# A change to a kernel

A Trainium2 kernel in raw Bass. Each change is traced through the code before it is run; then its result is given, and at the end why.

## The inputs

From the reference program:

~~~python
kernel_name = 'mk_conv_seq_d1_conv_nchw192_552333'
_drawn_inputs = setup_inputs
def setup_inputs(seed: int = 0):
    np.random.seed(seed)
    _w = jnp.asarray
    def _rec_inputs():
        import jax
        import jax.numpy as jnp
        _gk = jax.random.key(seed)
        x = -4.65e-05 + 0.9999 * jax.random.normal(jax.random.fold_in(_gk, 1), (4, 192, 256, 256), jnp.float32)
        return x
    x = _rec_inputs()
    def _L0_conv_setup():
        import jax, jax.numpy as jnp
        import numpy as np
        DIM = 192
        K = 3
        RED = 4
        B, H, W = (4, 256, 256)
        EPS = 1e-05
        def _make_mask():
            m = np.ones((DIM, 1, K, K), np.float32)
            m[:, :, K // 2, K // 2:] = 0.0
            m[:, :, K // 2 + 1:] = 0.0
            return jnp.asarray(m)
        MASK = _make_mask()
        key = jax.random.key(seed)
        ks = jax.random.split(key, 4)
        r = DIM // RED
        return {'x': jax.random.normal(ks[0], (B, DIM, H, W), jnp.float32), 'w1': jax.random.normal(ks[1], (r, DIM), jnp.float32) * 0.05, 'gamma': jnp.ones((r,), jnp.float32), 'beta': jnp.zeros((r,), jnp.float32), 'running_mean': jnp.zeros((r,), jnp.float32), 'running_var': jnp.ones((r,), jnp.float32), 'w2': jax.random.normal(ks[2], (DIM * K * K, r), jnp.float32) * 0.05, 'b2': jnp.zeros((DIM * K * K,), jnp.float32), 'bias': jnp.zeros((DIM,), jnp.float32)}
    _L0_conv_all = _L0_conv_setup()
    _L0_conv_in = {k: v for k, v in _L0_conv_all.items() if k in ('w1', 'gamma', 'beta', 'running_mean', 'running_var', 'w2', 'b2', 'bias', )}
    del _L0_conv_all
    return {
        "x": x,
        "L0_conv_w1": _L0_conv_in["w1"],
        "L0_conv_gamma": _L0_conv_in["gamma"],
        "L0_conv_beta": _L0_conv_in["beta"],
        "L0_conv_running_mean": _L0_conv_in["running_mean"],
        "L0_conv_running_var": _L0_conv_in["running_var"],
        "L0_conv_w2": _L0_conv_in["w2"],
        "L0_conv_b2": _L0_conv_in["b2"],
        "L0_conv_bias": _L0_conv_in["bias"],
    }
def setup_inputs(seed=0):
    import zlib
    import numpy as np
    out = dict(_drawn_inputs(seed))
    spreads = {'L0_conv_gamma': (1.0, 0.2),
     'L0_conv_beta': (0.0, 0.1),
     'L0_conv_running_mean': (0.0, 0.1),
     'L0_conv_running_var': (1.0, 0.6),
     'L0_conv_b2': (0.0, 0.1),
     'L0_conv_bias': (0.0, 0.1)}
    factors = {'L0_conv_w1': 8.0}
    for name, (base, spread) in spreads.items():
        noise = np.random.default_rng([zlib.crc32(name.encode()), seed]).standard_normal(out[name].shape)
        drawn = base * np.exp(spread * noise) if base else spread * noise
        out[name] = jnp.asarray(drawn.astype(out[name].dtype))
    for name, factor in factors.items():
        out[name] = (out[name] * factor).astype(out[name].dtype)
    return out
~~~

## The kernel

This version passes the check below.

~~~python
from contextlib import ExitStack
import numpy as np
import concourse.bass as bass
from concourse import mybir
F32 = mybir.dt.float32
ALU = mybir.AluOpType
ACT = mybir.ActivationFunctionType
B, C, H, W = 4, 192, 256, 256
HID = C // 4
TAPS = 4
EPS = 1e-5
P = 128
CG = 64
GPB = C // CG
TPG = 16
TPB = GPB * TPG
ROWS = 8
FREE = ROWS * W
RA = 4
AF = RA * W
PE_TAPS = (1, 0, 2)
MATS = 5
NT = B * TPB
S = 24
LEAD = 4
KEEP = S - LEAD
OTHERS = TPB - KEEP
PASS = 8
OUT = 3
BUSY = TPB - LEAD
BANK = 512
HI = 64
KH = GPB * TAPS // 2
PARTS = ((0, TAPS), (TAPS, KH), (KH, GPB * TAPS))
assert TPB % S == 0 and (OTHERS - LEAD) % PASS == 0 and PASS == 2 * LEAD
def ring(m):
    return (KEEP + (m if m < LEAD else (m - LEAD) % PASS)) % S
def order(pb, kind, m):
    return pb * TPB + (m if kind == "pass" else OTHERS + m)
def steps():
    before, at = [], [[] for _ in range(NT)]
    before += [("pass", 0, m) for m in range(OTHERS)] + [("keep", 0, r) for r in range(KEEP)]
    before += [("pass", 1, m) for m in range(LEAD)]
    for b in range(B):
        if b < B - 1:
            todo = [("pass", b + 1, m) for m in range(LEAD, OTHERS)] + [("again", b, j) for j in range(OTHERS)]
            todo += [("keep", b + 1, r) for r in range(KEEP)]
            for i in range(BUSY):
                at[b * TPB + i] += todo[len(todo) * i // BUSY:len(todo) * (i + 1) // BUSY]
            nxt = [("pass", b + 2, m) if b + 2 < B else ("again", b + 1, m) for m in range(LEAD)]
            for k in range(LEAD):
                at[b * TPB + BUSY + k].append(nxt[k])
        else:
            for j in range(LEAD, OTHERS):
                at[b * TPB + j - LEAD].append(("again", b, j))
    return before, at
BEFORE, LOADS = steps()
LAG = 2
LATE = 3
def slot_of(load):
    kind, b, m = load
    return ring(m) if kind == "pass" else m if kind == "keep" else (KEEP + m) % S
def counts():
    n, out = [0] * S, {}
    for load in BEFORE + [x for at in LOADS for x in at]:
        s = slot_of(load)
        n[s] += 16
        out[load] = (s, n[s])
    return out
LANDS = counts()
def pools():
    at = [[] for _ in range(NT + LAG)]
    for n, loads in enumerate(LOADS):
        for x in loads:
            kind, b, m = x
            if kind == "pass":
                at[n + LAG if n % TPB < BUSY else n // TPB * TPB + TPB].append(x)
            elif kind == "keep":
                at[(b - 1) * TPB + min(S + m + LATE, TPB - 1)].append(x)
    for k, x in enumerate(BEFORE[TPB:]):
        at[k // 2].insert(k % 2, x)
    return at
POOLS = pools()
def conv_kernel(nc, x, w1, gamma, beta, mean, var, w2, b2, bias, out):
    x_g = x.rearrange("b (g c) (h r) w -> (b g) (c h) (r w)", c=CG, h=2)
    out_g = out.rearrange("b (g c) (h r) w -> (b g) (c h) (r w)", c=CG, h=2)
    x_rows = x.rearrange("b (g c) (h r) w -> (b g) h r c w", c=CG, h=2)
    with ExitStack() as ctx:
        def sb(name, shape, dt=F32):
            return ctx.enter_context(nc.sbuf_tensor(name, shape, dt))
        def sem(name):
            return ctx.enter_context(nc.semaphore(name))
        slots = sb("slots", [P, S * FREE])
        outs = sb("outs", [P, OUT * FREE])
        halo = sb("halo", [P, W])
        mats = sb("mats", [P, MATS, P])
        w1_sb = sb("w1_sb", [P, GPB, HID])
        w2_sb = sb("w2_sb", [HI + HID + 1, KH, P])
        bias_sb = sb("bias_sb", [P, GPB])
        sums = sb("sums", [P, GPB, TPG])
        group_sums = sb("group_sums", [P, GPB])
        taps = sb("taps", [P, 2, GPB * TAPS])
        bn = sb("bn", [HI + HID, 8])
        h_sb = sb("h_sb", [HI + HID + 1, 1])
        GAMMA, BETA, MEAN, VAR, ROOT, RSTD, VAR_EPS, SHIFT = (bn[:, i:i + 1] for i in range(8))
        conv_ps = [ctx.enter_context(nc.psum_tensor(f"conv_ps{i}", [P, AF], F32)) for i in range(2)]
        hid_ps = ctx.enter_context(nc.psum_tensor("hid_ps", [P, BANK], F32))
        taps_ps = [ctx.enter_context(nc.psum_tensor(f"taps_ps{i}", [P, BANK], F32)) for i in range(3)]
        landed = [sem(f"landed{i}") for i in range(S)]
        stored = [sem(f"stored{i}") for i in range(OUT)]
        const_in = sem("const_in")
        halo_in = sem("halo_in")
        cleared = sem("cleared")
        ones_set = sem("ones_set")
        bn_set = sem("bn_set")
        pooled = sem("pooled")
        summed = sem("summed")
        hid_full = sem("hid_full")
        h_set = sem("h_set")
        taps_full = sem("taps_full")
        taps_set = sem("taps_set")
        mats_built = sem("mats_built")
        started = sem("started")
        first_tap_done = sem("first_tap_done")
        edge_done = sem("edge_done")
        ps_full = sem("ps_full")
        b_tap1 = sem("b_tap1")
        b_tap0 = sem("b_tap0")
        b_done = sem("b_done")
        done = sem("done")
        def slot(s):
            return slots[:, s * FREE:(s + 1) * FREE]
        def x_dram(b, i):
            return x_g[b * GPB + i // TPG][:, (i % TPG) * FREE:(i % TPG + 1) * FREE]
        def xt(n):
            return slot(n % TPB % S)
        def rows(t, lo, hi, c0=0, c1=W):
            return t.rearrange("p (r w) -> p r w", w=W)[:, lo:hi, c0:c1]
        def out_buf(n):
            return outs[:, n % OUT * FREE:(n % OUT + 1) * FREE]
        def tap(n, k):
            b, g = n // TPB, n % TPB // TPG
            return taps[:, b % 2, g * TAPS + k:g * TAPS + k + 1]
        def conv_load(n):
            b, i = n // TPB, n % TPB
            return LANDS["keep", b, i] if i < KEEP else LANDS["again", b, i - KEEP]
        def above(n):
            if n % TPG == 0:
                return halo[:, :]
            return xt(n - 1)[:, (ROWS - 1) * W:] if n % TPB % S == 0 else None
        block = ctx.enter_context(nc.Block())
        @block.sync
        def _(sp):
            def freed(m):
                sp.wait_ge(done, m + 1)
                if m % TPG < TPG - 1:
                    sp.wait_ge(edge_done, m + 2)
            def load(what):
                kind, b, m = what
                s, _ = LANDS[what]
                if kind == "pass":
                    if m < LEAD:
                        if b == 1:
                            sp.wait_ge(pooled, order(0, "pass", OTHERS - PASS + m) + 1)
                        elif b > 1:
                            freed((b - 1) * TPB - LEAD + m)
                    elif m < 2 * LEAD:
                        sp.wait_ge(pooled, order(b, "pass", m - LEAD) + 1)
                    elif m < 3 * LEAD:
                        if b:
                            freed((b - 1) * TPB + m - 2 * LEAD)
                    else:
                        sp.wait_ge(pooled, order(b, "pass", m - PASS) + 1)
                    i = KEEP + m
                elif kind == "keep":
                    if b:
                        freed((b - 1) * TPB + S + m)
                    elif m < LEAD:
                        sp.wait_ge(pooled, order(0, "pass", OTHERS - LEAD + m) + 1)
                    i = m
                else:
                    i = KEEP + m
                    if m < PASS and b < B - 1:
                        sp.wait_ge(pooled, order(b + 1, "pass", OTHERS - PASS + m) + 1)
                    else:
                        freed(b * TPB + i - S)
                sp.dma_start(slot(s), x_dram(b, i)).then_inc(landed[s], 16)
            def load_halo(g):
                if g:
                    sp.wait_ge(edge_done, (g - 1) * TPG + 1)
                else:
                    sp.wait_ge(cleared, 2)
                sp.dma_start(halo[1:P:2, :], x_rows[g][0, P - 1]).then_inc(halo_in, 16)
            for k, what in enumerate(BEFORE):
                load(what)
                if k == LEAD - 1:
                    sp.dma_start(w1_sb[:, :, :], w1).then_inc(const_in, 16)
                    for j, lo in enumerate((0, HI)):
                        sp.dma_start(w2_sb[lo:lo + HID, :, :], w2[j]).then_inc(const_in, 16)
                        sp.dma_start(w2_sb[lo + HID:lo + HID + 1, :, :], b2[j]).then_inc(const_in, 16)
                    sp.wait_ge(cleared, 2)
                    for lo in (0, HI):
                        for i, v in enumerate((gamma, beta, mean, var)):
                            sp.dma_start(bn[lo:lo + HID, i:i + 1], v.rearrange("(r a) -> r a", a=1))\
                              .then_inc(const_in, 16)
                    sp.dma_start(bias_sb[:, :], bias).then_inc(const_in, 16)
                    load_halo(0)
            for n in range(NT):
                for what in LOADS[n]:
                    load(what)
                if n % TPG == 4 and n // TPG + 1 < B * GPB:
                    load_halo(n // TPG + 1)
            for k in range(OUT):
                sp.wait_ge(stored[k], 32 * len(range(k, NT, OUT)))
        CONSTS = 16 * 14
        TAPS_SET = 3
        @block.gpsimd
        def _(gp):
            gp.memset(halo[:, :], 0.0).then_inc(cleared, 1)
            gp.memset(bn[:, :], 1.0).then_inc(cleared, 1)
            gp.memset(h_sb[:, :], 1.0).then_inc(ones_set, 1)
            for gg in range(B * GPB):
                b, g = gg // GPB, gg % GPB
                gp.wait_ge(taps_set, TAPS_SET * b + (1 if g == 0 else TAPS_SET))
                for j, k in enumerate(PE_TAPS):
                    m = 3 * gg + j
                    if m >= MATS:
                        if j < 2:
                            gp.wait_ge(ps_full, (gg - 1) * TPG)
                        else:
                            gp.wait_ge(first_tap_done, gg * TPG)
                    w = taps[:, b % 2, g * TAPS + k:g * TAPS + k + 1]
                    gp.affine_select(out=mats[:, m % MATS, :], in_=w.to_broadcast([P, P]),
                                     compare_op=ALU.is_equal, fill=0.0, base=0, pattern=[[-1, P]],
                                     channel_multiplier=1).then_inc(mats_built, 1)
        @block.scalar
        def _(act):
            def pool(what):
                kind, b, m = what
                s, lands = LANDS[what]
                i = KEEP + m if kind == "pass" else m
                act.wait_ge(landed[s], lands)
                act.activation(slot(s), slot(s), ACT.Copy, accum_out=sums[:, i // TPG, i % TPG:i % TPG + 1])\
                   .then_inc(pooled, 1)
            def store(n):
                i = n % TPG
                act.wait_ge(b_done, n + 1)
                act.dma_start(out_g[n // TPG][:, i * FREE + AF:(i + 1) * FREE], out_buf(n)[:, AF:])\
                   .then_inc(stored[n % OUT], 16)
                act.wait_ge(done, n + 1)
                act.dma_start(out_g[n // TPG][:, i * FREE:i * FREE + AF], out_buf(n)[:, 0:AF])\
                   .then_inc(stored[n % OUT], 16)
            def hidden(b):
                act.wait_ge(hid_full, b + 1)
                for lo in (0, HI):
                    act.activation(h_sb[lo:lo + HID, :], hid_ps[lo:lo + HID, 0:1], ACT.Relu,
                                   scale=GAMMA[lo:lo + HID, :], bias=SHIFT[lo:lo + HID, :]).then_inc(h_set, 1)
            def set_taps(b, part):
                lo, hi = PARTS[part]
                act.wait_ge(taps_full, 3 * b + part + 1)
                act.activation(taps[:, b % 2, lo:hi], taps_ps[part][:, 0:hi - lo], ACT.Copy).then_inc(taps_set, 1)
            def start(n):
                b, t, g = n // TPB, n % TPG, n % TPB // TPG
                s, lands = conv_load(n)
                act.wait_ge(landed[s], lands)
                if n >= OUT:
                    act.wait_ge(stored[n % OUT], 32 * (n // OUT))
                if t == 0:
                    act.wait_ge(taps_set, TAPS_SET * b + (1 if g == 0 else TAPS_SET))
                o = out_buf(n)
                act.activation(rows(o, 0, ROWS, 0, 1), bias_sb[:, g:g + 1].to_broadcast([P, ROWS]), ACT.Copy)
                act.activation(rows(o, 0, ROWS, 1, W), rows(xt(n), 0, ROWS, 0, W - 1), ACT.Identity, scale=tap(n, 3),
                               bias=bias_sb[:, g:g + 1]).then_inc(started, 1)
            first = BEFORE[:TPB]
            for what in first[:LEAD]:
                pool(what)
            act.wait_ge(bn_set, 1)
            act.activation(ROOT, VAR_EPS, ACT.Sqrt).then_inc(bn_set, 1)
            for what in first[LEAD:]:
                pool(what)
            act.wait_ge(bn_set, 11)
            act.wait_ge(ones_set, 1)
            hidden(0)
            set_taps(0, 0)
            start(0)
            for n in range(NT):
                b, i = n // TPB, n % TPB
                last_of_batch = i == TPB - 1
                if i == 0:
                    set_taps(b, 1)
                    set_taps(b, 2)
                if not last_of_batch:
                    start(n + 1)
                for what in POOLS[n]:
                    pool(what)
                if last_of_batch and n < NT - 1:
                    hidden(b + 1)
                    store(n)
                    set_taps(b + 1, 0)
                    start(n + 1)
                else:
                    store(n)
        @block.tensor
        def _(pe):
            def mm(out_ap, lhsT, rhs, start, stop):
                return nc.tensor.matmul(out_ap, lhsT, rhs, start=start, stop=stop)
            def net(b):
                pe.wait_ge(summed, b + 1)
                for lo in (0, HI):
                    for g in range(GPB):
                        last = mm(hid_ps[lo:lo + HID, 0:1], w1_sb[:, g, :], group_sums[:, g:g + 1],
                                  g == 0, g == GPB - 1)
                last.then_inc(hid_full, 1)
                for part, (first, end) in enumerate(PARTS):
                    lo = first // KH * HI
                    pe.wait_ge(h_set, 2 * b + (2 if lo else 1))
                    if b:
                        pe.wait_ge(taps_set, TAPS_SET * (b - 1) + part + 1)
                    for k in range(first, end):
                        last = mm(taps_ps[part][:, k - first:k - first + 1], w2_sb[lo:lo + HID + 1, k % KH, :],
                                  h_sb[lo:lo + HID + 1, :], True, True)
                    last.then_inc(taps_full, 1)
            pe.wait_ge(const_in, CONSTS)
            pe.wait_ge(pooled, TPB - 5)
            for _ in range(16):
                mm(hid_ps[0:HID, 0:GPB * HID], w1_sb[:, 0, :], w1_sb[:, :, :], True, True)
            net(0)
            for n in range(NT):
                b, i = n // TPB, n % TPB
                gg, t = n // TPG, n % TPG
                ps, x_n = conv_ps[n % 2], xt(n)
                s, lands = conv_load(n)
                d = [mats[:, (3 * gg + j) % MATS, :] for j in range(3)]
                if t == 0:
                    pe.wait_ge(halo_in, 16 * (gg + 1))
                pe.wait_ge(landed[s], lands)
                if n >= 2:
                    pe.wait_ge(done, n - 1)
                up = above(n)
                def taps_above(r, xr, ks):
                    nr = xr.shape[1] // W
                    for k in ks:
                        if k == 0:
                            last = mm(ps[:, r * W:(r + nr) * W], d[0], xr, True, False)
                        elif k == 1:
                            last = mm(rows(ps, r, r + nr, 1, W), d[1], rows(xr, 0, nr, 0, W - 1), False, False)
                        else:
                            last = mm(rows(ps, r, r + nr, 0, W - 1), d[2], rows(xr, 0, nr, 1, W), False, True)
                    return last
                if t == 0:
                    pe.wait_ge(mats_built, 3 * gg + 3)
                if up is not None:
                    taps_above(0, up, (0, 1, 2)).then_inc(edge_done, 1)
                    taps_above(1, x_n[:, 0:W], (0, 1, 2))
                    taps_above(2, x_n[:, W:3 * W], (0,)).then_inc(first_tap_done, 1)
                    taps_above(2, x_n[:, W:3 * W], (1, 2)).then_inc(ps_full, 1)
                else:
                    lo = s * FREE - W
                    taps_above(0, slots[:, lo:lo + 2 * W], (0,))
                    taps_above(2, x_n[:, W:3 * W], (0,)).then_inc(first_tap_done, 1)
                    taps_above(0, slots[:, lo:lo + 2 * W], (1, 2)).then_inc(edge_done, 1)
                    taps_above(2, x_n[:, W:3 * W], (1, 2)).then_inc(ps_full, 1)
                if i == TPB - 1 and n < NT - 1:
                    net(b + 1)
        @block.vector
        def _(dve):
            V = nc.vector
            dve.wait_ge(const_in, CONSTS)
            V.tensor_scalar(VAR_EPS, VAR, EPS, None, ALU.add).then_inc(bn_set, 1)
            dve.wait_ge(bn_set, 2)
            V.reciprocal(RSTD, ROOT).then_inc(bn_set, 1)
            dve.wait_ge(bn_set, 3)
            V.tensor_tensor(ROOT, RSTD, RSTD, ALU.mult).then_inc(bn_set, 1)
            dve.wait_ge(bn_set, 4)
            V.tensor_tensor(ROOT, ROOT, VAR_EPS, ALU.mult).then_inc(bn_set, 1)
            dve.wait_ge(bn_set, 5)
            V.tensor_scalar(ROOT, ROOT, -0.5, 1.5, ALU.mult, ALU.add).then_inc(bn_set, 1)
            dve.wait_ge(bn_set, 6)
            V.tensor_tensor(RSTD, RSTD, ROOT, ALU.mult).then_inc(bn_set, 1)
            dve.wait_ge(bn_set, 7)
            V.tensor_tensor(GAMMA, GAMMA, RSTD, ALU.mult).then_inc(bn_set, 1)
            dve.wait_ge(bn_set, 8)
            V.tensor_tensor(SHIFT, MEAN, GAMMA, ALU.mult).then_inc(bn_set, 1)
            dve.wait_ge(bn_set, 9)
            V.tensor_tensor(SHIFT, BETA, SHIFT, ALU.subtract).then_inc(bn_set, 1)
            dve.wait_ge(bn_set, 10)
            V.tensor_scalar(GAMMA, GAMMA, 1.0 / (H * W), None, ALU.mult).then_inc(bn_set, 1)
            def sum_groups(b):
                dve.wait_ge(pooled, (b + 1) * TPB)
                V.tensor_reduce(group_sums[:, :], sums[:, :, :], mybir.AxisListType.X, ALU.add).then_inc(summed, 1)
            def add_tap(o, xr, n, k):
                return V.scalar_tensor_tensor(o, xr, tap(n, k), o, ALU.mult, ALU.add)
            sum_groups(0)
            for n in range(NT):
                ob, ps, x_n = out_buf(n), conv_ps[n % 2], xt(n)
                dve.wait_ge(started, n + 1)
                add_tap(ob[:, AF:], x_n[:, AF - W:FREE - W], n, 1).then_inc(b_tap1, 1)
                dve.wait_ge(b_tap1, n + 1)
                add_tap(rows(ob, RA, ROWS, 1, W), rows(x_n, RA - 1, ROWS - 1, 0, W - 1), n, 0).then_inc(b_tap0, 1)
                dve.wait_ge(b_tap0, n + 1)
                add_tap(rows(ob, RA, ROWS, 0, W - 1), rows(x_n, RA - 1, ROWS - 1, 1, W), n, 2).then_inc(b_done, 1)
                if n % TPB == TPB - 1 and n < NT - 1:
                    sum_groups(n // TPB + 1)
                dve.wait_ge(ps_full, n + 1)
                V.tensor_tensor(ob[:, 0:AF], ob[:, 0:AF], ps[:, :], ALU.add).then_inc(done, 1)
_OUT = (B, C, H, W)
def kernel(**inputs):
    import concourse.bacc as bacc
    from concourse.bass_utils import run_bass_kernel_spmd
    a = {k.replace("L0_conv_", ""): np.asarray(v) for k, v in inputs.items()}
    w1 = np.ascontiguousarray(np.repeat(a["w1"].reshape(HID, GPB, CG).transpose(2, 1, 0), 2, axis=0))
    w2 = a["w2"].reshape(GPB, CG, 9, HID)[:, :, :TAPS, :]
    w2 = np.repeat(w2.transpose(3, 0, 2, 1).reshape(HID, 2, KH, CG), 2, axis=3)
    w2 = np.ascontiguousarray(w2.transpose(1, 0, 2, 3))
    b2 = a["b2"].reshape(GPB, CG, 9)[:, :, :TAPS]
    b2 = np.ascontiguousarray(np.repeat(b2.transpose(0, 2, 1).reshape(2, 1, KH, CG), 2, axis=3))
    bias = np.ascontiguousarray(np.repeat(a["bias"].reshape(GPB, CG).T, 2, axis=0))
    arrays = {"x": np.ascontiguousarray(a["x"]), "w1": w1, "gamma": a["gamma"], "beta": a["beta"],
              "mean": a["running_mean"], "var": a["running_var"], "w2": w2, "b2": b2, "bias": bias}
    nc = bacc.Bacc("TRN2", target_bir_lowering=False, num_devices=1, dynamic_dma_scratch_size=256)
    aps = [nc.dram_tensor(f"{k}_dram", v.shape, mybir.dt.from_np(v.dtype), kind="ExternalInput").ap()
           for k, v in arrays.items()]
    out = nc.dram_tensor("out_dram", _OUT, F32, kind="ExternalOutput").ap()
    conv_kernel(nc, *aps, out)
    r = run_bass_kernel_spmd(nc, [{f"{k}_dram": v for k, v in arrays.items()}], core_ids=[0])
    return r.results[0]["out_dram"]
~~~

## The check

Each version is built for the chip and then run in the instruction-level simulator with its race detector on. The run must end, and the outputs must be finite and agree with the reference within bounds. A version can fail by a data race, a semaphore race, a deadlock, NaN or inf, wrong values, a read of memory that it has not written, or a refusal by the build. The simulator fills memory that was never written with NaN and refuses most reads of bytes that still belong to an earlier tile.

## Change 1, to the kernel above

~~~diff
--- before.py
+++ after.py
@@ -28,6 +28,7 @@
 PASS = 8
 OUT = 3
 BUSY = TPB - LEAD
+MIXED = 8
 BANK = 512
 HI = 64
 KH = GPB * TAPS // 2
@@ -43,8 +44,13 @@
     before += [("pass", 1, m) for m in range(LEAD)]
     for b in range(B):
         if b < B - 1:
-            todo = [("pass", b + 1, m) for m in range(LEAD, OTHERS)] + [("again", b, j) for j in range(OTHERS)]
-            todo += [("keep", b + 1, r) for r in range(KEEP)]
+            todo = [("pass", b + 1, m) for m in range(LEAD, OTHERS)]
+            todo += [("again", b, j) for j in range(OTHERS - MIXED)]
+            late = [("again", b, j) for j in range(OTHERS - MIXED, OTHERS)]
+            for r in range(KEEP):
+                todo.append(("keep", b + 1, r))
+                if r % 2:
+                    todo += late[r // 2:r // 2 + 1]
             for i in range(BUSY):
                 at[b * TPB + i] += todo[len(todo) * i // BUSY:len(todo) * (i + 1) // BUSY]
             nxt = [("pass", b + 2, m) if b + 2 < B else ("again", b + 1, m) for m in range(LEAD)]
@@ -183,7 +189,7 @@
                     if m < PASS and b < B - 1:
                         sp.wait_ge(pooled, order(b + 1, "pass", OTHERS - PASS + m) + 1)
                     else:
-                        freed(b * TPB + i - S)
+                        freed(b * TPB + (i - S if b < B - 1 else (m - LEAD) * 3 // 2))
                 sp.dma_start(slot(s), x_dram(b, i)).then_inc(landed[s], 16)
             def load_halo(g):
                 if g:
~~~

### Trace

1. The hunks in order.
   - `MIXED = 8` is a new count.
   - `steps()` holds back the last eight "again" loads (j = 20..27). It places `late[k]` after keep r = 2k+1, for batches 0..2. This touches slots 16..23, `landed`, and `LANDS`.
   - In `load`, the "again" branch for the last batch changes from `freed(b * TPB + i - S)` to `freed(b * TPB + (m - LEAD) * 3 // 2)`. This touches the waits on `done` and `edge_done` ahead of a DMA into slot (20+m)%24.

2. Are all loads still issued? `r % 2` is true for r = 1,3,..19, so `late[0:1]`..`late[9:10]` are taken. The last two slices are empty, so eight loads are placed. The total stays 24+20+20+8 = 72. All of them fall in positions 0..43.

3. Does the interleave break slot order? again j = 20+k is tile 40+k, in slots 16..19 for k = 0..3 and 20..23 for k = 4..7. Slot 16 is also keep 16's. again 20 follows keep 1, and keep 16 comes later, waiting on `freed((b-1)*48+40)`, which is tile 40 itself. again 23 (slot 19) follows keep 7, before keep 19. `counts()` follows the same list, so `LANDS` agrees.

4. Can the interleave hang the sync queue? again 20+k stands behind keep 2k+1, which waits for local tile 25+2k done and tile 26+2k's edge.
   - k = 0: tiles 25 and 26, against tile 40 to be loaded.
   - k = 7: tiles 39 and 40, against tile 47.
   - Scalar calls `start(47)` at i = 46. It pools keep r at i = 27+r, after `start(28+r)`, beyond the tile 24+r that keep r needs.
   - The halo load at i = 36 comes after 60 entries, the last being keep 10 (tile 34 done, tile 35's edge). Its halo is needed at tile 48.
   
   No cycle forms.

5. For batches 0..2, j ≥ 8 still uses `i - S`. again 24..27 wait for tiles 20..23, whose slots 20..23 they overwrite. That branch holds.

6. Last batch, m ≥ 4: the slot held local tile m-4, and the wait is now on (m-4)*3//2.
   - m = 4 gives 0, m = 5 gives 1, m = 14 gives 15 (old tile 10), and m = 27 gives 34 (old tile 23).
   - The target is never below the old one. At 15 and 31 the edge wait is skipped, but `done` there follows `ps_full` of a later tile. The Trainium skill (TensorE page) states that matmuls complete in program order, so the older edge reads are covered.
   - Hang? m = 24 waits for local tile 30 done and tile 31's edge, ahead of the halo for tile 32. Neither needs that halo. m = 27 loads tile 47 and waits for 34. No cycle.

7. Do any last-batch "again" loads have m < 4? Yes. For b = 2, `nxt` has b+2 = B, so it issues `("again", 3, m)` for m = 0..3 at positions 2*48+44+m = 140..143. The condition `m < PASS and b < B - 1` is false for b = 3, so the changed line applies, with negative values and floor division:
   - m = 0: -12//2 = -6, `freed(138)`; the old value was 140.
   - m = 1: -9//2 = -5, `freed(139)`; old 141.
   - m = 2: -3, `freed(141)`; old 142.
   - m = 3: -3//2 = -2, `freed(142)`; old 143.

8. Who holds slot 20 then? Tile 140 is local 44, and 44 % 24 = 20. The m = 0 DMA writes slot 20 after `done` ≥ 139 and `edge_done` ≥ 140. Could an earlier sync wait supply the missing order? The last todo entry, keep(3,19), waits on `freed(96+43)` = `freed(139)`: `done` ≥ 140, `edge_done` ≥ 141. That covers everything up to tile 139, plus tile 140's edge matmuls. It does not cover vector's three `add_tap` reads of `x_n` for tile 140, tile 140's last two matmuls on `x_n[:, W:3 * W]`, or tile 141's read of the last row through `slots[:, lo:lo + 2 * W]`.

9. Can something else order them? The halo load at local 36 waits only on tile 128's edge. Scalar's waits do not hold sync. Nothing between keep 19 and this DMA waits for `done` ≥ 141. For m = 1, slot 21 holds tile 141, and `freed(139)` is already met, so that DMA goes too while tile 141 is unread. m = 2 and 3 are short by one tile each.

10. Could `landed` fail before the data? For m = 0, tensor passed its wait on `landed[20]` before the edge increment that sync sees, so slot 20's old count is settled for that engine. For m = 1 no such link exists. The slot 20 overwrite is issued first. Wrong values could follow, but only after the unordered write.

11. The reordering and the over-long waits stand. The floor of negative numbers lets four prefetches for batch 3 run ahead of batch 2's last readers on every schedule. The forecast is a data race on slots 20 and 21, between sync's DMA writes and the vector and tensor reads of tiles 140 and 141.

Verdict before the run: it fails with a data race (chance of passing: 3 in 100).

### Result

The version failed with a data race.

~~~text
RaceCondition: Single-core race (core 0)
WRITE(slots) without proper synchronization with prior op READ(slots) which is PE instruction #951, but this WRITE is only synchronized with PE instructions through #950. The current op is SDMA packets on HWDGE queue of SP (qSPDynamicHW) engines 0,1,2,3,4,5,6,7,8,9,10,11,12,13,14,15 (#300 on engine 0).
Prior Instruction I-4161 :  PE Matmult out=[dt.float32@conv_ps0_set+513:[[1024, 128], [256, 2], [1, 255]]] in=[dt.float32@slots_set+41216:[[49152, 128], [256, 2], [1, 255]], dt.float32@mats_set:[[640, 128], [1, 128]]] start_tensor_calc=False stop_tensor_calc=False tile_size=(128, 128) tile_position=(0, 0) 
Current Instruction I-749 :  SP DMACopy wait:S[edge_done]>=140 out=[dt.float32@slots_set+40960:[[49152, 128], [1, 2048]]] in=[dt.float32@x_dram_set+41951232:[[32768, 128], [1, 2048]]] queue=qSPDynamicHW mode=Copy oob_is_err=True cce_op=AluOpType.bypass single_packet=False ant_dge_precooked=True  update:S[landed20]+=16
  Fi
~~~

## Trying a fix

Steps 7 and 8 found this: `edge_done` >= 140 is `freed(138)`, and the write at 40960 is slot 20. PE instruction #951 reads 41216 for tile 140. A repair must give m = 0..3 of the last batch the wait `i - S`, keeping the longer waits elsewhere.

~~~diff
--- before.py
+++ after.py
@@ -190,5 +190,5 @@
                         sp.wait_ge(pooled, order(b + 1, "pass", OTHERS - PASS + m) + 1)
                     else:
-                        freed(b * TPB + (i - S if b < B - 1 else (m - LEAD) * 3 // 2))
+                        freed(b * TPB + (i - S if b < B - 1 or m < LEAD else (m - LEAD) * 3 // 2))
                 sp.dma_start(slot(s), x_dram(b, i)).then_inc(landed[s], 16)
             def load_halo(g):
~~~

For m = 0..3 the targets return to tiles 140..143, so each DMA follows the last reads of its slot. From m = 4 on the target is never below the old holder. The remaining risk is a hang from the longer waits: m = 24 stands before the halo of local tile 32 and needs only tile 31's edge, so none is expected. The interleaved loads could hide a second fault, but their slot orders hold when recounted. Chance of passing: 94 in 100.

The patched version passed the check.

The check confirms the patched line. It cures the fault: m = 0..3 again wait for the tile in their slot. It gives up nothing of the change from m = 4 on. The patched version was not run on a chip. "must give" is too strong, since a later wait would also be safe. "needs only tile 31's edge" is false: `freed` at local tile 30 also waits for its `done`.

## Why change 1 failed

A DMA may overwrite a slot only after every engine's last read of it. The rule comes from the code and the message. Before the change, `i - S` named the slot's holder for every m that reached this wait; for m < `PASS` in batches 0..2 the branch waits on `pooled` instead.

A chip would be exposed too. The Trainium skill's SBUF page says engine and DMA ports are separate, and its architecture page calls unsynced access to the same memory a real hazard.

The trace in hindsight. The forecast was right; steps 7 and 8 decided it.

Step 11 is short: "on slots 20 and 21". Loads m = 2 and 3 wait on 141 and 142 for tiles 142 and 143, so slots 22 and 23 are unordered as well. Step 9's "while tile 141 is unread" is too strong: nothing orders those reads, but they may have happened. Step 8's list of uncovered readers, and the forecast after it, leave out scalar's read of `xt(n)` in `start(140)`: `done` ≥ 140 follows only `start(139)`, and tile 140's edge matmuls do not wait for `started`. Step 11's "run ahead of batch 2's last readers on every schedule" is too strong in the same way: on every schedule the order is missing, but the DMAs need not in fact come first. Step 4's "tile 26+2k's edge" does not hold for k = 3: keep 7 waits with `freed` at local tile 31, where the edge wait is skipped. That is one wait fewer, so its conclusion that no cycle forms is not affected. Step 11 also blames the floor alone: -12//2 and -6//2 are exact, so for m = 0 and 2 the factor 3/2 on a negative offset is the whole fault, and the floor adds to it only for m = 1 and 3.

The patched version keeps the interleave and the longer waits, and its pass agrees with the conclusions of steps 3 to 6. No `landed` count race was reported. The patch brings back `freed(141)` for slot 21.

To carry over. When a wait index is rescaled, evaluate it at every index the branch receives, including prefetches below the offset, where a factor above one moves a negative offset earlier and floor division can round it further down. Compare each result with the tile that still occupies the slot.
